# A change to a kernel

A Trainium2 kernel in Tile for eight cores. Each change is traced through the code before it is run; then its result is given, and at the end why.

## The inputs

From the reference program:

~~~python
kernel_name = 'mk_sandwich_d1_jaxref_r8_614a85'
_drawn_inputs = setup_float32
def setup_float32(seed: int=0):
    np.random.seed(seed)
    _w = jnp.asarray
    def _L0_attn_setup():
        import jax, jax.numpy as jnp
        import numpy as np
        DIM = 128
        key = jax.random.key(0)
        kx, kw = jax.random.split(key)
        x = jax.random.normal(kx, (4, 256, DIM), dtype=jnp.float32)
        W_qkv = jax.random.normal(kw, (3 * DIM, DIM), dtype=jnp.float32) * DIM ** (-0.5)
        return {'x': x, 'W_qkv': W_qkv}
    _L0_attn_in = _L0_attn_setup()
    def _L0_ffn_setup():
        import jax, jax.numpy as jnp
        import numpy as np
        D_IN, D_HID = (128, 512)
        def _ternary(key, shape):
            return jax.random.randint(key, shape, -1, 2).astype(jnp.float32)
        def _tlin(x, w, s):
            return jnp.einsum('bsi,oi->bso', x, w) * s
        key = jax.random.key(0)
        ks = jax.random.split(key, 12)
        inv = lambda fan: 1.0 / np.sqrt(fan).astype(np.float32)
        return {'x': jax.random.normal(ks[0], (4, 256, D_IN), dtype=jnp.float32), 'w1_w': _ternary(ks[1], (D_HID, D_IN)), 'w1_s': jax.random.uniform(ks[2], (D_HID,), dtype=jnp.float32) * inv(D_IN), 'w2_w': _ternary(ks[3], (D_HID, D_IN)), 'w2_s': jax.random.uniform(ks[4], (D_HID,), dtype=jnp.float32) * inv(D_IN), 'h1_w': _ternary(ks[5], (D_HID, D_HID)), 'h1_s': jax.random.uniform(ks[6], (D_HID,), dtype=jnp.float32) * inv(D_HID), 'h2_w': _ternary(ks[7], (D_HID, D_HID)), 'h2_s': jax.random.uniform(ks[8], (D_HID,), dtype=jnp.float32) * inv(D_HID), 'w3_w': _ternary(ks[9], (D_IN, D_HID)), 'w3_s': jax.random.uniform(ks[10], (D_IN,), dtype=jnp.float32) * inv(D_HID)}
    _L0_ffn_in = _L0_ffn_setup()
    _d = {'L0_attn_x': _L0_attn_in['x'], 'L0_attn_W_qkv': _L0_attn_in['W_qkv'], 'L0_ffn_w1_w': _L0_ffn_in['w1_w'], 'L0_ffn_w1_s': _L0_ffn_in['w1_s'], 'L0_ffn_w2_w': _L0_ffn_in['w2_w'], 'L0_ffn_w2_s': _L0_ffn_in['w2_s'], 'L0_ffn_h1_w': _L0_ffn_in['h1_w'], 'L0_ffn_h1_s': _L0_ffn_in['h1_s'], 'L0_ffn_h2_w': _L0_ffn_in['h2_w'], 'L0_ffn_h2_s': _L0_ffn_in['h2_s'], 'L0_ffn_w3_w': _L0_ffn_in['w3_w'], 'L0_ffn_w3_s': _L0_ffn_in['w3_s']}
    _x0 = _d['L0_attn_x']
    _d['L0_attn_x'] = jax.random.normal(jax.random.fold_in(jax.random.key(0), 1), (8, 256, 128), dtype=_x0.dtype)
    del _x0
    return _d
def setup_float32(seed=0):
    import zlib
    import numpy as np
    out = dict(_drawn_inputs(seed))
    spreads = {}
    factors = {}
    for name, (base, spread) in spreads.items():
        noise = np.random.default_rng([zlib.crc32(name.encode()), seed]).standard_normal(out[name].shape)
        drawn = base * np.exp(spread * noise) if base else spread * noise
        out[name] = jnp.asarray(drawn.astype(out[name].dtype))
    for name, factor in factors.items():
        out[name] = (out[name] * factor).astype(out[name].dtype)
    return out
def setup_inputs():
    return {k: jnp.asarray(v).astype(jnp.bfloat16) for k, v in setup_float32(0).items()}
~~~

## The kernel

This version passes the check below.

~~~python
import math
from concourse import bass, mybir
from concourse.kernels.custom_comms.operand import get_peer_info
from concourse.libnrt import PhysicalAddress
F32 = mybir.dt.float32
BF16 = mybir.dt.bfloat16
I32 = mybir.dt.int32
ALU = mybir.AluOpType
ACT = mybir.ActivationFunctionType
AX = mybir.AxisListType
ENG = mybir.EngineType
EPS = 1e-5
GROUPS = [list(range(8))]
def input_shard_spec():
    return {"L0_attn_x": (("core_a", "core_b", "hbm"), None, None)}
def kernel(tc, ins, outs):
    nc = tc.nc
    with (
        tc.sbuf_pool(name="const", bufs=1) as cp,
        tc.sbuf_pool(name="wk", bufs=2) as wk,
        tc.psum_pool(name="ps", bufs=1) as ps,
    ):
        every = cp.tile([128, 8, 256], BF16, name="every")
        with tc.manual_schedule():
            fin, ffn = attention(tc, nc, ins, cp, wk, ps)
            with tc.collective(replica_groups=GROUPS, shared_outs=[every[:]], sems=2) as cc:
                ffn()
                gather(tc, nc, cc, every, fin, outs[0])
def eps_columns():
    left = 128 * EPS
    cols = []
    for i in range(3):
        step = 2.0 ** (math.floor(math.log2(left ** 0.5)) - 7)
        e = step * math.floor(left ** 0.5 / step)
        cols.append(e)
        left -= e * e
    return cols
def root_of(arm):
    for pnc in range(8):
        pa = PhysicalAddress(arm.pa.node_id, arm.pa.rid, pnc)
        if pa.to_logical() == arm.logical - arm.logical % 8:
            return pa
    raise ValueError(arm)
def gather(tc, nc, cc, every, fin, out):
    for arm in tc.SwitchCoreId([ENG.Pool, ENG.SP], n=128):
        rank = arm.logical % 8
        root = root_of(arm)
        to = get_peer_info(arm.pa, root)
        if rank:
            for t in range(2):
                cc.remote_dma(every[:, rank, 128 * t:128 * t + 128], fin[:, t], remote_sem=cc.sems[rank // 4],
                              pid=to.peer_pid, routing_id=to.peer_routing_id, dma_engine_mask=to.peer_dma_mask)
            continue
        cc.wait_entry_barrier(synchronizes=[])
        nc.gpsimd.dma_start(out=out[0].rearrange("(p t) d -> p t d", t=2), in_=fin[:])
        arrivals = [0, 0]
        for pnc in range(8):
            pa = PhysicalAddress(arm.pa.node_id, arm.pa.rid, pnc)
            if pa.to_logical() % 8:
                arrivals[pa.to_logical() % 8 // 4] += 2 * get_peer_info(pa, root).peer_dma_mask.bit_count()
        for g, rows in enumerate((slice(1, 4), slice(4, 8))):
            cc.wait_inc(cc.sems[g], arrivals[g], acquire=[every[:, rows]])
            nc.sync.dma_start(out=out[rows].rearrange("r (p t) d -> p r (t d)", t=2), in_=every[:, rows])
def attention(tc, nc, ins, cp, wk, ps):
    V = nc.vector
    A = nc.scalar
    T = nc.tensor
    G = nc.gpsimd
    S = nc.sync
    wqkv = ins["L0_attn_W_qkv"]
    def bank(i, shape, name, dtype=F32):
        return ps.tile(shape, dtype, name=name, tag=f"bank{i}")
    xt = cp.tile([128, 2, 128], BF16, name="xt")
    S.dma_start(out=xt[:], in_=ins["L0_attn_x"][0].rearrange("(p t) d -> p t d", t=2))
    wq = cp.tile([128, 3, 128], BF16, name="wq")
    A.dma_start(out=wq[:], in_=wqkv[:, :].rearrange("(j e) d -> e j d", j=3))
    w3 = cp.tile([128, 512], BF16, name="w3")
    A.preload_act_table_set("natural_log_exp_and_others")
    wT = {n: cp.tile([128, 1 if n[0] == "w" else 4, 512], BF16, name=n + "T") for n in ("h1", "w1", "w2", "h2")}
    for n in wT:
        S.dma_start_transpose(out=wT[n][:], in_=ins[f"L0_ffn_{n}_w"][:, :])
    ones = cp.tile([128, 512], BF16, name="ones")
    V.memset(ones[:, 0:128], 1.0)
    V.memset(ones[:, 128:512], 1.0)
    vaug = cp.tile([128, 2, 132], BF16, name="vaug")
    for i, e in enumerate(eps_columns()):
        V.memset(vaug[:, :, 128 + i:129 + i], e)
    V.memset(vaug[:, :, 131:132], 1.0)
    ident = cp.tile([128, 128], BF16, name="ident")
    G.affine_select(out=ident[:], in_=ones[:, 0:128], compare_op=ALU.is_equal, fill=0.0, base=0,
                    pattern=[[-1, 128]], channel_multiplier=1)
    cen = cp.tile([128, 128], BF16, name="cen")
    V.tensor_scalar(cen[:], ident[:], -1.0 / 128, None, ALU.add)
    s3 = cp.tile([128, 1], BF16, name="s3")
    sb = {n: cp.tile([128, 512], BF16, name=n + "s") for n in wT}
    for n in wT:
        G.dma_start(out=sb[n][:], in_=ins[f"L0_ffn_{n}_s"][:].rearrange("(o c) -> o c", o=1).broadcast_to([128, 512]))
    G.dma_start(out=w3[:], in_=ins["L0_ffn_w3_w"][:, :])
    G.dma_start(out=s3[:], in_=ins["L0_ffn_w3_s"][:].rearrange("(p c) -> p c", c=1))
    ws = {n: cp.tile(list(wT[n].shape), BF16, name=n + "w") for n in wT}
    def scale(eng, n, k):
        eng.tensor_tensor(ws[n][:, k], wT[n][:, k], sb[n][:], ALU.mult)
    wb = bank(7, [128, 512], "wb")
    def heat(n, cols=512, rhs=ones):
        for _ in range(n):
            T.matmul(wb[:, 0:cols], ones[:, 0:128], rhs[:, 0:cols], start=True, stop=True)
    mv1 = cp.tile([128, 2, 2], F32, name="mv1")
    l1 = wk.tile([128, 2], F32, name="l1")
    r1 = wk.tile([128, 2], F32, name="r1")
    st1 = [wk.tile([128, 6], F32, name="st1") for _ in range(2)]
    V.bn_stats(out=st1[0][:], in_=xt[:, 0])
    V.bn_stats(out=st1[1][:], in_=xt[:, 1])
    for t in range(2):
        V.bn_aggr(out=mv1[:, t], in_=st1[t][:])
    for t in range(2):
        A.activation(l1[:, t:t + 1], mv1[:, t, 1:2], ACT.Ln, bias=EPS)
    for t in range(2):
        A.activation(r1[:, t:t + 1], l1[:, t:t + 1], ACT.Exp, scale=-0.5)
    negm = wk.tile([128, 2], F32, name="negm")
    V.tensor_scalar(negm[:], mv1[:, :, 0], -1.0, None, ALU.mult)
    v1e = wk.tile([128, 2], F32, name="v1e")
    V.tensor_scalar(v1e[:], mv1[:, :, 1], 1.0 + EPS, None, ALU.add)
    heat(5)
    m_ps = bank(0, [128, 128], "m_ps")
    T.matmul(m_ps[:], wq[:, 0], wq[:, 1], start=True, stop=True)
    wv_ps = bank(6, [128, 128], "wv_ps")
    T.matmul(wv_ps[:], wq[:, 2], cen[:], start=True, stop=True)
    msb = cp.tile([128, 128], BF16, name="msb")
    A.mul(msb[:], m_ps[:], 128.0 ** -0.5)
    heat(1, 256)
    xh = wk.tile([128, 2, 128], BF16, name="xh")
    xhT = cp.tile([128, 2, 128], BF16, name="xhT")
    tT = cp.tile([128, 2, 128], BF16, name="tT")
    for t in range(2):
        V.tensor_scalar(xh[:, t], xt[:, t], mv1[:, t, 0:1], r1[:, t:t + 1], ALU.subtract, ALU.mult)
    for t in range(2):
        xhT_ps = bank(2 + t, [128, 128], f"xhT_ps{t}", BF16)
        T.transpose(xhT_ps[:], xh[:, t], ident[:])
        (V.tensor_copy if t else A.copy)(xhT[:, t], xhT_ps[:])
    heat(2, 128)
    for t in range(2):
        t_ps = bank(4 + t, [128, 128], f"t_ps{t}")
        T.matmul(t_ps[:], msb[:], xhT[:, t], start=True, stop=True)
        (V.tensor_copy if t else A.copy)(tT[:, t], t_ps[:])
    wvT = cp.tile([128, 128], BF16, name="wvT")
    A.copy(wvT[:], wv_ps[:])
    xc = cp.tile([128, 2, 128], F32, name="xc")
    for t in range(2):
        A.activation(xc[:, t], xt[:, t], ACT.Identity, bias=negm[:, t:t + 1])
    s_ps = []
    st_ps = []
    heat(1, 48, tT[:, 0])
    for h in range(2):
        s_ps.append(bank(h, [128, 2, 128], f"s_ps{h}"))
        T.matmul(s_ps[h][:], tT[:, h], xhT[:], start=True, stop=True)
    v_ps = bank(6, [128, 2, 128], "v_ps")
    for t in range(2):
        T.matmul(v_ps[:, t], xhT[:, t], wvT[:], start=True, stop=True)
    for h in range(2):
        st_ps.append(bank(2 + h, [128, 2, 128], f"st_ps{h}"))
        for m in range(2):
            T.matmul(st_ps[h][:, m], xhT[:, m], tT[:, h], start=(m == 0), stop=False)
    A.copy(vaug[:, :, 0:128], v_ps[:])
    d3 = cp.tile([128, 128], BF16, name="d3")
    w3T = cp.tile([128, 4, 128], BF16, name="w3T")
    scale(G, "h1", 1)
    scale(G, "h1", 2)
    G.tensor_scalar(d3[:], cen[:], s3[:], 1.0, ALU.mult, ALU.mult)
    scale(G, "w1", 0)
    scale(G, "w2", 0)
    mx = [wk.tile([128, 1], F32, name="mx") for _ in range(2)]
    dg = [wk.tile([128, 128], BF16, name="dg") for _ in range(2)]
    for h in range(2):
        V.reduce_max(out=mx[h][:], in_=s_ps[h][:].rearrange("p a b -> p (a b)"), axis=AX.X)
    for h in range(2):
        V.tensor_scalar(dg[h][:], ident[:], mx[h][:], -1.0, ALU.mult, ALU.mult)
    scale(V, "h1", 0)
    pT = []
    for h in range(2):
        for m in range(2):
            T.matmul(st_ps[h][:, m], ones[:, 0:128], dg[h][:], start=False, stop=(m == 1))
        pT.append(wk.tile([128, 2, 128], BF16, name="pT"))
        A.activation(pT[h][:], st_ps[h][:], ACT.Exp)
    u = []
    ua = []
    for h in range(2):
        ua.append(bank((6, 2)[h], [128, 131], f"ua{h}"))
        u.append(bank(h, [128, 132], f"u{h}"))
        for m in range(2):
            T.matmul(ua[h][:], pT[h][:, m], vaug[:, m, 0:131], start=(m == 0), stop=(m == 1))
        for m in range(2):
            T.matmul(u[h][:], pT[h][:, m], vaug[:, m], start=(m == 0), stop=(m == 1))
    mu = wk.tile([128, 2], F32, name="mu")
    l2 = wk.tile([128, 2], F32, name="l2")
    r2 = wk.tile([128, 2], F32, name="r2")
    i2 = wk.tile([128, 2], F32, name="i2")
    q2 = wk.tile([128, 2], F32, name="q2")
    cr = wk.tile([128, 2], F32, name="cr")
    b3 = wk.tile([128, 2], F32, name="b3")
    l3 = wk.tile([128, 2], F32, name="l3")
    r3 = wk.tile([128, 2], F32, name="r3")
    hs = [slice(h, h + 1) for h in range(2)]
    for h in range(2):
        sq = wk.tile([128, 131], BF16, name="sq")
        A.activation(sq[:], ua[h][:], ACT.Square, scale=128.0 ** -0.5, accum_out=mu[:, hs[h]])
    for h in range(2):
        A.activation(l2[:, hs[h]], mu[:, hs[h]], ACT.Ln)
    for h in range(2):
        A.activation(r2[:, hs[h]], l2[:, hs[h]], ACT.Exp, scale=-0.5)
    for h in range(2):
        V.tensor_scalar(q2[:, hs[h]], u[h][:, 131:132], u[h][:, 131:132], -EPS, ALU.mult, ALU.mult)
        if h:
            V.reciprocal(out=i2[:], in_=mu[:])
        uc = wk.tile([128, 128], BF16, name="uc")
        V.scalar_tensor_tensor(uc[:], u[h][:, 0:128], 2.0 / 128, xc[:, h], ALU.mult, ALU.mult, accum_out=cr[:, hs[h]])
    V.tensor_tensor(b3[:], q2[:], i2[:], ALU.mult)
    V.tensor_tensor(b3[:], b3[:], v1e[:], ALU.add)
    V.tensor_tensor(cr[:], cr[:], r2[:], ALU.mult)
    V.tensor_tensor(b3[:], b3[:], cr[:], ALU.add)
    A.activation(l3[:], b3[:], ACT.Ln)
    A.activation(r3[:], l3[:], ACT.Exp, scale=-0.5)
    A.preload_act_table_set("silu_and_others")
    x2c = cp.tile([128, 2, 128], BF16, name="x2c")
    for h in range(2):
        V.scalar_tensor_tensor(x2c[:, h], u[h][:, 0:128], r2[:, hs[h]], xc[:, h], ALU.mult, ALU.add)
    p3 = bank(5, [128, 4, 128], "p3")
    heat(5, 128, uc)
    for k in range(4):
        T.matmul(p3[:, k], w3[:, 128 * k:128 * k + 128], d3[:], start=True, stop=True)
    x2 = cp.tile([128, 2, 128], F32, name="x2")
    def residual(h):
        V.scalar_tensor_tensor(x2[:, h], u[h][:, 0:128], r2[:, hs[h]], xt[:, h], ALU.mult, ALU.add)
    nT = cp.tile([128, 2, 128], BF16, name="nT")
    n = []
    n_ps = [bank(3, [128, 128], "n_ps0", BF16), bank(4, [128, 128], "n_ps1", BF16)]
    for t in range(2):
        xn = wk.tile([128, 128], BF16, name="xn")
        V.tensor_scalar(xn[:], x2c[:, t], r3[:, t:t + 1], None, ALU.mult)
        T.transpose(n_ps[t][:], xn[:], ident[:])
    heat(2, 128)
    for t in range(2):
        V.tensor_copy(nT[:, t], n_ps[t][:])
    fin = cp.tile([128, 2, 128], BF16, name="fin")
    def ffn():
        for k in range(2):
            scale(G, "h2", k)
        scale(V, "h1", 3)
        def up(w, h, b, lo, hi, name):
            t = bank(b, [128, hi - lo, 128], f"{name}_{h}{lo}")
            for c in range(lo, hi):
                T.matmul(t[:, c - lo], ws[w][:, 0, 128 * c:128 * c + 128], nT[:, h], start=True, stop=True)
            return {c: t[:, c - lo:hi - lo] for c in range(lo, hi)}
        a1 = [up("w1", 0, 6, 0, 4, "a1")]
        a2 = [up("w2", 0, 7, 0, 2, "a2")]
        a1.append(up("w1", 1, 3, 0, 4, "a1"))
        a2[0].update(up("w2", 0, 2, 2, 4, "a2"))
        a2.append(up("w2", 1, 4, 0, 4, "a2"))
        residual(0)
        residual(1)
        act = []
        for h in range(2):
            hh = wk.tile([128, 4, 128], BF16, name="hh")
            sg = wk.tile([128, 4, 128], BF16, name="sg")
            for lo, hi in ((0, 2), (2, 4)) if h == 0 else ((0, 4),):
                A.activation(sg[:, lo:hi], a1[h][lo][:, 0:hi - lo], ACT.Silu)
            for lo in (0, 2):
                V.tensor_tensor(hh[:, lo:lo + 2], a2[h][lo][:, 0:2], sg[:, lo:lo + 2], ALU.mult)
            act.append(hh)
        for k in range(2, 4):
            scale(V, "h2", k)
        A.preload_act_table_set("gelu_and_others")
        def hidden(w, rhs, name, banks, k_outer):
            where = {}
            for i, lo, hi in banks:
                t = bank(i, [128, hi - lo, 128], f"{name}{lo}")
                for c in range(lo, hi):
                    where[c] = (t, c - lo, c == lo, c == hi - 1)
            order = [(k, c) for k in range(4) for c in range(4)] if k_outer else [(k, c) for c in range(4) for k in range(4)]
            for k, c in order:
                t, j, first, last = where[c]
                T.matmul(t[:, j], w[:, k, 128 * c:128 * c + 128], rhs[:, k], start=(k == 0 and (first or not k_outer)),
                         stop=(k == 3 and (last or not k_outer)))
            return [(where[lo][0][:], lo, hi) for _, lo, hi in banks]
        def gelu(pieces, name):
            g = wk.tile([128, 4, 128], BF16, name=name)
            for piece, lo, hi in pieces:
                A.activation(g[:, lo:hi], piece, ACT.Gelu)
            return g
        def outp(g, y):
            for k in range(4):
                T.matmul(y[:], g[:, k], w3T[:, k], start=(k == 0), stop=(k == 3))
        g1 = []
        g2 = []
        p = hidden(ws["h1"], act[0], "b1_0", ((0, 0, 2), (1, 2, 4)), True)
        g1.append(gelu(p, "g1_0"))
        p = hidden(ws["h1"], act[1], "b1_1", ((6, 0, 2), (3, 2, 4)), True)
        g1.append(gelu(p, "g1_1"))
        V.tensor_copy(w3T[:], p3[:])
        p = hidden(ws["h2"], g1[0], "b2_0", ((7, 0, 4),), True)
        g2.append(gelu(p, "g2_0"))
        y = [bank(3, [128, 128], "y0"), bank(5, [128, 128], "y1")]
        p = hidden(ws["h2"], g1[1], "b2_1", ((4, 0, 2), (0, 2, 3), (1, 3, 4)), False)
        g2.append(gelu(p, "g2_1"))
        outp(g2[0], y[0])
        A.preload_act_table_set("natural_log_exp_and_others")
        outp(g2[1], y[1])
        ys = []
        mv4 = wk.tile([128, 2, 2], F32, name="mv4")
        for h in range(2):
            st4 = wk.tile([128, 6], F32, name="st4")
            ysb = wk.tile([128, 128], F32, name="ysb")
            V.bn_stats(out=st4[:], in_=y[h][:])
            if h:
                V.tensor_copy(ys[0][:], y[0][:])
            V.bn_aggr(out=mv4[:, h], in_=st4[:])
            ys.append(ysb)
        V.tensor_copy(ys[1][:], y[1][:])
        l4 = wk.tile([128, 2], F32, name="l4")
        r4 = wk.tile([128, 2], F32, name="r4")
        A.activation(l4[:], mv4[:, :, 1], ACT.Ln, bias=EPS)
        A.activation(r4[:], l4[:], ACT.Exp, scale=-0.5)
        for h in range(2):
            V.scalar_tensor_tensor(fin[:, h], ys[h][:], r4[:, h:h + 1], x2[:, h], ALU.mult, ALU.add)
    return fin, ffn
~~~

## The check

Each version is built for the chip and then run in the instruction-level simulator with its race detector on. The run must end, and the outputs must be finite and agree with the reference within bounds. A version can fail by a data race, a semaphore race, a deadlock, NaN or inf, wrong values, a read of memory that it has not written, or a refusal by the build. The simulator fills memory that was never written with NaN and refuses most reads of bytes that still belong to an earlier tile. Tile gives a tile its slot at its first write; tiles of one tag take their slots in the order in which the code first writes them, while other ready work may be reordered; a deadlock over slots is found when the kernel is built.

## Change 1, to the kernel above

~~~diff
--- before.py
+++ after.py
@@ -91,6 +91,8 @@
                     pattern=[[-1, 128]], channel_multiplier=1)
     cen = cp.tile([128, 128], BF16, name="cen")
     V.tensor_scalar(cen[:], ident[:], -1.0 / 128, None, ALU.add)
+    nhalf = cp.tile([128, 2], F32, name="nhalf")
+    V.memset(nhalf[:], -0.5)
     s3 = cp.tile([128, 1], BF16, name="s3")
     sb = {n: cp.tile([128, 512], BF16, name=n + "s") for n in wT}
     for n in wT:
@@ -302,23 +304,16 @@
         p = hidden(ws["h2"], g1[1], "b2_1", ((4, 0, 2), (0, 2, 3), (1, 3, 4)), False)
         g2.append(gelu(p, "g2_1"))
         outp(g2[0], y[0])
-        A.preload_act_table_set("natural_log_exp_and_others")
         outp(g2[1], y[1])
-        ys = []
         mv4 = wk.tile([128, 2, 2], F32, name="mv4")
+        r4 = wk.tile([128, 2], F32, name="r4")
+        v4 = wk.tile([128, 2], F32, name="v4")
         for h in range(2):
             st4 = wk.tile([128, 6], F32, name="st4")
-            ysb = wk.tile([128, 128], F32, name="ysb")
             V.bn_stats(out=st4[:], in_=y[h][:])
-            if h:
-                V.tensor_copy(ys[0][:], y[0][:])
             V.bn_aggr(out=mv4[:, h], in_=st4[:])
-            ys.append(ysb)
-        V.tensor_copy(ys[1][:], y[1][:])
-        l4 = wk.tile([128, 2], F32, name="l4")
-        r4 = wk.tile([128, 2], F32, name="r4")
-        A.activation(l4[:], mv4[:, :, 1], ACT.Ln, bias=EPS)
-        A.activation(r4[:], l4[:], ACT.Exp, scale=-0.5)
+            G.tensor_scalar(v4[:, h:h + 1], mv4[:, h, 1:2], EPS, None, ALU.add)
+            G.tensor_tensor(r4[:, h:h + 1], v4[:, h:h + 1], nhalf[:, 0:1], ALU.pow)
         for h in range(2):
-            V.scalar_tensor_tensor(fin[:, h], ys[h][:], r4[:, h:h + 1], x2[:, h], ALU.mult, ALU.add)
+            V.scalar_tensor_tensor(fin[:, h], y[h][:], r4[:, h:h + 1], x2[:, h], ALU.mult, ALU.add)
     return fin, ffn
~~~

### Trace

1. The diff, hunk by hunk.
- Hunk 1 adds `nhalf`, a [128, 2] F32 tile in the bufs=1 pool `cp`, and `V.memset(nhalf[:], -0.5)` after the write of `cen`.
- Hunk 2a drops `A.preload_act_table_set("natural_log_exp_and_others")` between `outp(g2[0], y[0])` and `outp(g2[1], y[1])`.
- Hunk 2b drops `ys`, the two `ysb` tiles (tag `ysb`, F32 [128,128]) and both copies out of `y`.
- Hunk 2c drops `l4` and the Ln/Exp pair; `r4` moves up, and `v4` [128, 2] F32 is new in `wk`.
- Hunk 2d adds, per h, `G.tensor_scalar(v4...)` and `G.tensor_tensor(r4..., ALU.pow)` on the Pool engine.
- Hunk 2e makes the final `V.scalar_tensor_tensor` read `y[h]` in PSUM (banks 3 and 5) in place of `ys[h]` in SBUF.

2. `nhalf`: who writes it, and under what name? `V.memset(nhalf[:], -0.5)` writes all 128 partitions and both columns. The only reader is `nhalf[:, 0:1]` in the Pool `tensor_tensor`, near the end. The memset is Vector and the read is Pool, so a semaphore is needed; `tc.manual_schedule()` surrounds the code, but the file holds no explicit waits for compute at all: `cen`, written by V, is read by `G.tensor_scalar(d3[:], cen[:], s3[:], ...)`. Dependencies between engines are therefore derived from tile accesses, and the `nhalf` read gets one the same way. The name is not shadowed: `nhalf` is a local of `attention`, and `ffn` is a closure within it.

3. Is the closure safe on `G`? `ffn` uses `G`, defined as `G = nc.gpsimd` in `attention`; inside `ffn` the names assigned include `t`, `a1`, `act`, `g1`, `p`, `y`, `h`, `k`, `lo`, `hi`, `mv4`, `r4`, `v4`. None of `G`, `nhalf`, `EPS`, `x2`, `fin` is assigned inside, so each resolves outside. `r4` and `v4` are assigned before use in `ffn`.

4. Pool operands: is any in PSUM? `G.tensor_scalar(v4[:, h:h + 1], mv4[:, h, 1:2], EPS, None, ALU.add)` reads `mv4` from `wk`, which is `tc.sbuf_pool`, and writes `v4` there too. `G.tensor_tensor` reads `v4` and `nhalf`, both SBUF, and writes `r4` in SBUF. The PSUM page of the Trainium skill bars GpSimd from PSUM, and no operand here touches it. Shapes are [128,1] throughout; `mv4[:, h, 1:2]` is [128,1].

5. Is `ALU.pow` with two tensor inputs on Pool legal? The Trainium skill does not list the ALU operations of a Pool `tensor_tensor`. The printed kernel uses Pool `tensor_tensor` with `ALU.mult` on BF16 and Pool `tensor_scalar` with mult/mult; pow appears nowhere else. The shape of the line is telling but not proof: the exponent is laid out as a tensor instead of an immediate, with a constant tile built solely for it. Legality of pow remains open; nothing printed refuses it, and the dtypes are F32 on all three operands, which removes the mixed-dtype question.

6. Numerical test of pow. The base is variance + 1e-5, at least 1e-5 and positive, so a fractional exponent gives no NaN. (v+eps)^-0.5 equals exp(-0.5 ln(v+eps)), the replaced pair. `v4` column h and `r4` column h use the same h as `mv4[:, h]`. bn_aggr puts mean at 0 and variance at 1, as `mv1[:, t, 1:2]` with Ln and `mv1[:, :, 0]` negated as mean show. The final expression is (y·r4)+x2, with no mean subtraction, as before.

7. Pool to Pool through SBUF: `v4` is written by one Pool instruction and read by the next. The GPSIMD page warns that consecutive Pool instructions do not order the eight cores, when a core reads partitions that a different core wrote. Here partition p of `v4` is written and read at the same partition, so the same core owns both. The producer and consumer also share the tile `v4`, so a tracked edge exists. The same-core order plus that edge closes it.

8. Vector reading `r4` column-wise: `r4[:, h:h + 1]` is a pointer scalar written by Pool. It is a cross-engine RAW on a tile, tracked. The dependence on `mv4[:, h]` runs V→G. In trip h=0: V bn_stats(y0), V bn_aggr(mv4[:,0]), G add, G pow. Trip h=1 repeats for column 1. V's second bn_aggr writes mv4[:,1], disjoint from Pool's read of mv4[:,0,1], so no cycle and no overlap arises.

9. Is `y[h]` still alive at the final read? Banks: `y = [bank(3, [128, 128], "y0"), bank(5, [128, 128], "y1")]`, tags `bank3` and `bank5` with bufs=1. The next tile of `bank3` after y0: the `b2_1` pieces use banks 4, 0, 1; none uses 3 or 5. No allocation follows. So y0 and y1 hold their slots until the end, and the longer read delays nobody. Earlier tile of bank 3 is `b1_12`, read by gelu "g1_1"; of bank 5 is `p3`, read by `V.tensor_copy(w3T[:], p3[:])`. Both reads precede the outp matmuls.

10. Does the final instruction have too many PSUM inputs? `V.scalar_tensor_tensor(fin[:, h], y[h][:], r4[:, h:h + 1], x2[:, h], ...)` has one PSUM tensor, `y[h]`, and one SBUF tensor, `x2`. The PSUM page allows at most one PSUM tensor input, and the pointer scalar is in SBUF. The `x2` form in `residual` has the same layout: `u[h]` in PSUM, `r2`, `xt`. The output `fin` is BF16 in SBUF, so the 4-byte PSUM write rule is not met.

11. Bank conflicts: could a TensorE write in bank 5 meet a Vector read? `outp(g2[1], y[1])` writes bank 5; V.bn_stats(y1) and the final read of y1 depend on it by RAW. y0's reads in bank 3 and PE writes in bank 5 are different banks. `heat` uses bank 7's `wb` only, before `ffn`. No ScalarE access reaches 3 or 5 at the end. Closed.

12. Removed preload: which ACT functions follow? The last ACT work is `gelu(p, "g2_1")` under `gelu_and_others`, and the Ln and Exp that needed the dropped set are gone with it. No activation after it. No ScalarE instruction waits on the preload, and `gather` uses Pool and SP only.

13. Pool queue and the gather: `cc.remote_dma(... fin[:, t] ...)` and `nc.gpsimd.dma_start(out=out[0]..., in_=fin[:])` sit on Pool behind the four new instructions. They wait on V's fin writes; the pow instructions wait on V's bn_aggr, which wait on PE. The order on Pool is add, pow, add, pow, then the sends, so nothing Pool holds back is needed by an earlier Pool instruction. No cycle. `cc.sems` and `arrivals` are unchanged.

14. `wk` slots: `r4`, `v4`, `mv4` are first tiles of their tags, each allocated once; `st4` twice with bufs=2. Space: `ysb` (two of 512 bytes) and `l4` leave, and `v4` and `nhalf` enter, so the total falls.

15. Weighing: no race, no lifetime fault and no arithmetic change was found. The riskiest new access is the Pool `ALU.pow` on `v4` and `nhalf`; its operands are F32 in SBUF, written first by `V.memset(nhalf[:], -0.5)` and the Pool add. The remaining doubt is a build refusal of pow there. The forecast is that the version passes.

Verdict before the run: it passes the check (chance of passing: 83 in 100).

### Result

The version passed the check.

## Why change 1 passed

A near version was refused by the build:

~~~text
AssertionError: tensor_scalar on nc.gpsimd: op0=add and op1=pow must each be one of bypass, add, subtract, mult, max, min, is_equal, is_gt, is_ge, is_le, is_lt, the Pool engine's TENSOR_SCALAR op set (neuron-cc: NCC_IXCG966 "Instruction engine check failed (Pool)"; a bit-vector op pair is a Vector-engine-only form there, NCC_IBIR766). not_equal and the bit-vector ops run on nc.vector.tensor_scalar; divide, pow, mod and abs_max on neither engine's tensor_scalar
~~~

From that version to this one:

~~~diff
--- before.py
+++ after.py
@@ -92,4 +92,6 @@
     cen = cp.tile([128, 128], BF16, name="cen")
     V.tensor_scalar(cen[:], ident[:], -1.0 / 128, None, ALU.add)
+    nhalf = cp.tile([128, 2], F32, name="nhalf")
+    V.memset(nhalf[:], -0.5)
     s3 = cp.tile([128, 1], BF16, name="s3")
     sb = {n: cp.tile([128, 512], BF16, name=n + "s") for n in wT}
@@ -306,9 +308,11 @@
         mv4 = wk.tile([128, 2, 2], F32, name="mv4")
         r4 = wk.tile([128, 2], F32, name="r4")
+        v4 = wk.tile([128, 2], F32, name="v4")
         for h in range(2):
             st4 = wk.tile([128, 6], F32, name="st4")
             V.bn_stats(out=st4[:], in_=y[h][:])
             V.bn_aggr(out=mv4[:, h], in_=st4[:])
-            G.tensor_scalar(r4[:, h:h + 1], mv4[:, h, 1:2], EPS, -0.5, ALU.add, ALU.pow)
+            G.tensor_scalar(v4[:, h:h + 1], mv4[:, h, 1:2], EPS, None, ALU.add)
+            G.tensor_tensor(r4[:, h:h + 1], v4[:, h:h + 1], nhalf[:, 0:1], ALU.pow)
         for h in range(2):
             V.scalar_tensor_tensor(fin[:, h], y[h][:], r4[:, h:h + 1], x2[:, h], ALU.mult, ALU.add)
~~~

The change could most easily have broken at the new Pool arithmetic that replaces the Ln/Exp pair. It holds because the power is a two-tensor instruction: `G.tensor_tensor(r4[:, h:h + 1], v4[:, h:h + 1], nhalf[:, 0:1], ALU.pow)`, with the addition kept apart as `G.tensor_scalar(v4[:, h:h + 1], mv4[:, h, 1:2], EPS, None, ALU.add)`.

The near version fused both as `G.tensor_scalar(r4[:, h:h + 1], mv4[:, h, 1:2], EPS, -0.5, ALU.add, ALU.pow)`. Its build stopped with "op0=add and op1=pow must each be one of" a list that has add and lacks pow; the message also says pow runs "on neither engine's tensor_scalar". The deciding rule comes from that message. The remaining `tensor_scalar` uses only add, and `nhalf` supplies the exponent as a tensor, written in full by `V.memset(nhalf[:], -0.5)`. That Pool `tensor_tensor` accepts pow is shown by this build passing, not by a skill page; no run on a chip is shown.

The longer life of `y` also holds: `y0` and `y1` are the last tiles of tags `bank3` and `bank5`, and the final instruction has one PSUM tensor input, `y[h]`, with `x2` in SBUF. Partition p of `v4` is written and read by the same Q7 core, since both operands start at partition 0.

The trace in hindsight. The forecast was right. Steps 4 and 5 carry the decision: step 4 places every Pool operand in SBUF, and step 5 left the legality of pow on Pool `tensor_tensor` open, resting on a guess that the result settles at the build.

Step 9 calls the earlier `bank3` tile `b1_12`, which f"{name}{lo}" gives for the name `b1_1` and lo=2, so that name is right. Recounted: `ysb` two slots of 512 bytes leave, as step 14 says.

Step 5 says "The printed kernel uses Pool `tensor_tensor` with `ALU.mult` on BF16 and Pool `tensor_scalar` with mult/mult", which is accurate.

To carry over. When a fused operation moves to Pool, check each op against the set of that instruction form: pow was refused in Pool `tensor_scalar` and accepted by the build in `tensor_tensor` with the exponent as a tensor.
